# A change to a kernel

A Trainium2 kernel in raw Bass. Each change is traced through the code before it is run; then its result is given, and at the end why.

## The inputs

The reference program's inputs, by name, type and shape:

~~~text
x: float32 [6250, 256]
src: int32 [106250]
dst: int32 [106250]
edge_attr_2: float32 [106250, 2]
edge_attr_256: float32 [106250, 256]
L0_gnn_Wq: float32 [256, 256]
L0_gnn_bq: float32 [256]
L0_gnn_Wk: float32 [256, 256]
L0_gnn_bk: float32 [256]
L0_gnn_Wv: float32 [256, 256]
L0_gnn_bv: float32 [256]
L0_gnn_We: float32 [256, 256]
L0_gnn_Ws: float32 [256, 256]
L0_gnn_bs: float32 [256]
L1_gnn_W_forward: float32 [64, 256]
L1_gnn_W_reverse: float32 [64, 256]
L1_gnn_attn_forward: float32 [1, 4, 64]
~~~

## The kernel

This version passes the check below. Parts that the changes do not touch are left out, as marked.

~~~python
from contextlib import ExitStack
import concourse.bass as bass
from concourse import mybir
P = 128
N, E, D = 6250, 106250, 256
NT = (N + P - 1) // P
NPAD = NT * P
LAST_NODES = N - (NT - 1) * P
G = 8
ROWS = G * P
STEP = ROWS - 1
NG = (E - 1 + STEP - 1) // STEP
LAST_ROWS = E - (NG - 1) * STEP
PAD_DST = 8191.0
FAR = -1e38
TABW = 264
MSGW = TABW + 1
ALL_ROUNDS = ROWS // P
XP = (1, 3)
XCOLS = len(XP) * 2 * P
assert NG <= P and LAST_ROWS < ROWS and NG % 4 == 0
NRANK, DIDX, END, DIR0, DIR1 = range(5)
NF = 5
ALU = mybir.AluOpType
ACT = mybir.ActivationFunctionType
AX = mybir.AxisListType
F32 = mybir.dt.float32
I32 = mybir.dt.int32
def at_least(eng, sem, value):
    if isinstance(value, int) and value <= 0:
        return
    eng.wait_ge(sem, value)
def hold(eng, sem, value, passed):
    at_least(eng, sem, value)
    if not isinstance(value, int):
        eng.sem_inc(passed, 1)
def sweep(eng, body, first, last, stop, ways=2):
    for i in range(first):
        body(i, i % ways)
    with eng.Fori(first // ways, last // ways) as turn_:
        for k in range(ways):
            body(turn_ * ways + k, k)
    for i in range(last, stop):
        body(i, i % ways)
def uses(g, buf, per_use, ways=2):
    return (g - buf) * (per_use // ways) + per_use
class Scope:
    def __init__(self, nc, ctx):
        self.nc, self.ctx = nc, ctx
    def sb(self, name, shape, dt=F32):
        return self.ctx.enter_context(self.nc.sbuf_tensor(name, shape, dt))
    def ps(self, name, shape):
        return self.ctx.enter_context(self.nc.psum_tensor(name, shape, F32))
    def sem(self, name):
        return self.ctx.enter_context(self.nc.semaphore(name))
def prepare_edges(nc, keep, nodes, x, weights, src, dst, edge_attr_2, pen_d, off_d, tab0, tab1):
    with ExitStack() as ctx:
        m = Scope(nc, ctx)
        srci, dsti = m.sb("srci", [P, ROWS], I32), m.sb("dsti", [P, ROWS], I32)
        srcf, dstf, dstc = m.sb("srcf", [P, ROWS]), m.sb("dstf", [P, ROWS]), m.sb("dstc", [P, ROWS])
        dirs = m.sb("dirs", [P, ROWS, 2])
        cut = m.sb("cut", [P, ROWS + 1])
# ... lines 63 to 76 left out
        jobs = []
        for half in range(2):
            for k, a in floats.items():
                out = metaf[:, :, k * G + 4 * half:k * G + 4 * half + 4].rearrange("p g t -> p t g")
                jobs.append((a, half, out))
            for k, a in ((0, srcf[:, :]), (1, dstc[:, :])):
                out = ends[:, :, 4 * half:4 * half + 4, k].rearrange("p g t -> p t g")
                jobs.append((a, half, out))
        block = ctx.enter_context(nc.Block())
        @block.sync
# ... lines 87 to 114 left out
        def _(pool):
            pool.memset(ident[:, :], 0.0).then_inc(s_id, 1)
            pool.wait_ge(s_id, 1)
            pool.affine_select(out=ident[:, :], in_=ident[:, :], compare_op=ALU.not_equal, fill=1.0,
                               base=0, pattern=[[-1, P]], channel_multiplier=1).then_inc(s_id, 1)
            pool.iota(keep["iotai"][:, :], pattern=[[1, ROWS]], base=0, channel_multiplier=0).then_inc(s_id, 1)
            pool.iota(pcoli[:, :], pattern=[[0, 1]], base=0, channel_multiplier=1).then_inc(s_id, 1)
# ... lines 122 to 153 left out
            v.tensor_scalar(nrank[:, :], rank[:, :], -1.0, None, ALU.mult).then_inc(s_cols, 1)
            for n, (_, _, out) in enumerate(jobs):
                v.wait_ge(s_tr, n + 1)
                v.tensor_copy(out, pt[n % 2][:, 0:4 * NG].rearrange("p (t g) -> p t g", t=4)).then_inc(s_ev, 1)
            v.wait_ge(s_tr, len(jobs) + 1)
            v.tensor_reduce(topf[:, 0:1], pt[0][0:1, 0:NG], AX.X, ALU.max).then_inc(s_top, 1)
            v.wait_ge(s_top, 1)
            v.tensor_copy(topi[:, :], topf[:, 0:1]).then_inc(s_top, 1)
            v.tensor_copy(keep["low"][:, :], pt[0][0:1, P:P + NG]).then_inc(s_top, 1)
        @block.tensor
        def _(pe):
            pe.wait_ge(s_id, 2)
            pe.wait_ge(s_cols, 2)
            for n, (a, half, _) in enumerate(jobs):
                at_least(pe, s_ev, n - 1)
                for t in range(4):
                    lo = (4 * half + t) * P
                    last = pe.transpose(pt[n % 2][:, t * NG:(t + 1) * NG], a[0:NG, lo:lo + P], ident[0:NG, 0:NG])
                last.then_inc(s_tr, 1)
            pe.wait_ge(s_ev, len(jobs))
            pe.wait_ge(s_off, 3)
            pe.transpose(pt[0][0:1, P:P + NG], low[0:NG, :], ident[0:NG, 0:NG])
            pe.transpose(pt[0][0:1, 0:NG], span[0:NG, :], ident[0:NG, 0:NG]).then_inc(s_tr, 1)
WAYS = 4
def live_tile(i):
    return not isinstance(i, int) or 0 <= i < NT
def norm_sums(v, i, b, x, st, mv, q):
    v.bn_stats(st[b][:, :], x).then_inc(q["stats"], 1)
    hold(v, q["stats"], i + 1, q["passed"])
    v.bn_aggr(mv[b][:, :], st[b][:, :]).then_inc(q["mv"], 1)
def norm_factors(v, i, b, mv, nrm, q):
    v.wait_ge(q["root"], i + 1)
    v.reciprocal(nrm[b][:, 0:1], nrm[b][:, 2:3]).then_inc(q["recip"], 1)
    v.wait_ge(q["recip"], i + 1)
    v.scalar_tensor_tensor(out=nrm[b][:, 1:2], in0=mv[b][:, 0:1], scalar=-1.0, in1=nrm[b][:, 0:1],
                           op0=ALU.mult, op1=ALU.mult).then_inc(q["nrm"], 1)
def norm_root(a, i, b, mv, nrm, eps, q):
    a.wait_ge(q["mv"], i + 1)
    a.activation(nrm[b][:, 2:3], mv[b][:, 1:2], ACT.Sqrt, bias=eps[:, 0:1]).then_inc(q["root"], 1)
def norm_relu(a, i, b, x, h, nrm, q):
    hold(a, q["nrm"], i + 1, q["relu"])
    hold(a, q["turned"], i + 1 - WAYS, q["relu"])
    a.activation(h[b][:, :], x, ACT.Relu, bias=nrm[b][:, 1:2], scale=nrm[b][:, 0:1]).then_inc(q["h"], 1)
def turn(pe, i, b, h, hps, ident, q):
    pe.wait_ge(q["h"], i + 1)
    at_least(pe, q["hT"], i - 1)
    for k in range(2):
        last = pe.transpose(hps[b % 2][:, k * P:(k + 1) * P], h[b][:, k * P:(k + 1) * P], ident[:, :])
    last.then_inc(q["turned"], 1)
def copy_turned(a, i, b, hps, hT, q):
    a.wait_ge(q["turned"], i + 1)
    at_least(a, q["proj"], i + 1 - WAYS)
    a.activation(hT[b][:, :], hps[b % 2][:, 0:D], ACT.Copy).then_inc(q["hT"], 1)
def project_nodes(nc, keep, nodes, q_d, kv_d, skip_d):
    with ExitStack() as ctx:
        m = Scope(nc, ctx)
        X, W, bias = nodes["x"], nodes["W"], nodes["bias"]
        ways = range(WAYS)
        h = [m.sb(f"h{b}", [P, D]) for b in ways]
        hT = [m.sb(f"hT{b}", [P, D]) for b in ways]
        res = [m.sb(f"res{b}", [P, 4 * D]) for b in ways]
        st = [m.sb(f"st{b}", [P, 6]) for b in ways]
        mv = [m.sb(f"mv{b}", [P, 2]) for b in ways]
        nrm = [m.sb(f"nrm{b}", [P, 3]) for b in ways]
        eps = m.sb("eps", [P, 1])
        hps = [m.ps(f"hps{b}", [P, 512]) for b in range(2)]
        proj = [m.ps(f"proj{b}", [P, 4 * D]) for b in range(2)]
        q = {n: m.sem(f"n0_{n}") for n in ("passed", "relu", "stats", "mv", "root", "recip", "nrm", "h", "turned", "hT",
                                           "proj", "sum", "res", "scaled", "eps")}
        s_out = [m.sem(f"n0_out{b}") for b in ways]
        ident = keep["ident"]
        block = ctx.enter_context(nc.Block())
        @block.sync
        def _(sp):
            def store(i, b):
                sp.wait_ge(q["res"], i + 1)
                rows = bass.ds(i * P, P)
                sp.dma_start(q_d[rows, :], res[b][:, 0:D]).then_inc(s_out[b], 16)
                sp.dma_start(kv_d[rows, :], res[b][:, D:3 * D]).then_inc(s_out[b], 16)
                sp.dma_start(skip_d[rows, :], res[b][:, 3 * D:]).then_inc(s_out[b], 16)
            sweep(sp, store, WAYS, NT - 1, NT, WAYS)
            for b in ways:
                sp.wait_ge(s_out[b], 48 * ((NT + WAYS - 1 - b) // WAYS))
            sp.wait_ge(nodes["cleared"], 16 * (3 + len(XP)))
        @block.vector
        def _(v):
            v.memset(eps[:, :], 1e-5).then_inc(q["eps"], 1)
            def finish(i, b):
                v.wait_ge(q["proj"], i + 1)
                if not (isinstance(i, int) and i < WAYS):
                    v.wait_ge(s_out[b], uses(i, b, 48, WAYS) - 48)
                for k in range(2):
                    last = v.tensor_tensor(res[b][:, k * 512:(k + 1) * 512], proj[b % 2][:, k * 512:(k + 1) * 512],
                                           bias[:, k * 512:(k + 1) * 512], ALU.add)
                last.then_inc(q["sum"], 1)
                v.wait_ge(q["sum"], i + 1)
                v.tensor_tensor(res[b][:, 3 * D:], res[b][:, 3 * D:], X[:, i, :], ALU.add).then_inc(q["res"], 1)
            def step(i, b):
                if live_tile(i):
                    norm_sums(v, i, b, X[:, i, :], st, mv, q)
                if live_tile(i - 1):
                    norm_factors(v, i - 1, (b - 1) % WAYS, mv, nrm, q)
                if isinstance(i, int) and i == 1:
                    v.wait_ge(nodes["w"], 128)
                    v.tensor_scalar(W[:, :, 0:D], W[:, :, 0:D], 32.0 ** -0.5, None, ALU.mult)
                    v.tensor_scalar(bias[:, 0:D], bias[:, 0:D], 32.0 ** -0.5, None, ALU.mult).then_inc(q["scaled"], 1)
                    v.wait_ge(q["scaled"], 1)
                if live_tile(i - 3):
                    finish(i - 3, (b - 3) % WAYS)
            v.wait_ge(nodes["loaded"], 32)
            sweep(v, step, 2 * WAYS, NT - 1, NT + 3, WAYS)
        @block.scalar
        def _(a):
            a.wait_ge(q["eps"], 1)
            def step(i, b):
                if live_tile(i):
                    norm_root(a, i, b, mv, nrm, eps, q)
                if live_tile(i - 1):
                    norm_relu(a, i - 1, (b - 1) % WAYS, X[:, i - 1, :], h, nrm, q)
                if live_tile(i - 2):
                    copy_turned(a, i - 2, (b - 2) % WAYS, hps, hT, q)
            sweep(a, step, 2 * WAYS, NT - 1, NT + 2, WAYS)
        @block.tensor
        def _(pe):
            def project(i, b):
                pe.wait_ge(q["hT"], i + 1)
                at_least(pe, q["sum"], i - 1)
                for n in range(2):
                    for k in range(2):
                        last = pe.matmul(proj[b % 2][:, n * 512:(n + 1) * 512], hT[b][:, k * P:(k + 1) * P],
                                         W[:, k, n * 512:(n + 1) * 512], start=(k == 0), stop=(k == 1))
                last.then_inc(q["proj"], 1)
            def step(i, b):
                if live_tile(i):
                    turn(pe, i, b, h, hps, ident, q)
                if isinstance(i, int) and i == 1:
                    pe.wait_ge(q["scaled"], 1)
                if live_tile(i - 1):
                    project(i - 1, (b - 1) % WAYS)
            sweep(pe, step, 2 * WAYS, NT - 1, NT + 1, WAYS)
def edge_layer(nc, keep, layer, pen_d, tab, off_d=None, kv_d=None, q_d=None, edge_attr=None, We_d=None, fr_d=None):
    first = layer == 0
    H = 8 if first else 4
    C = D // 8 if first else 64
    PARTS = 4 if first else 2
    TP = G // PARTS
    FRW = 2 * (C + H)
    DEN = D
    with ExitStack() as ctx:
        m = Scope(nc, ctx)
        L = f"L{layer}_"
        two = range(2)
        if first:
            KV = [m.sb(f"{L}KV{b}", [P, G, 2 * D]) for b in two]
            Q = [m.sb(f"{L}Q{b}", [P, G, D]) for b in two]
            ea = [m.sb(f"{L}ea{b}", [P, G, D]) for b in two]
            eaT = [m.sb(f"{L}eaT{b}", [P, 4 * P]) for b in two]
            We = m.sb(f"{L}We", [P, 2, D])
            VAL = [m.sb(f"{L}VE{b}", [P, G, D]) for b in two]
            spread = [m.sb(f"{L}spread{b}", [P, XCOLS]) for b in two]
            Qn = [m.sb(f"{L}Qn{b}", [P, D]) for b in two]
            T = m.ps(f"{L}T", [P, 512])
            Qx = m.ps(f"{L}Qx", [P, 512])
            Ep = [m.ps(f"{L}E{b}", [P, 512]) for b in two]
        else:
            FR = [m.sb(f"{L}FR{b}", [P, G, FRW]) for b in two]
            VAL = [m.sb(f"{L}M{b}", [P, G, C + H]) for b in two]
        idx = [m.sb(f"{L}idx{b}", [P, G, 2], I32) for b in range(4)]
        alpha = [m.sb(f"{L}alpha{b}", [P, G, H]) for b in two]
        pen = [m.sb(f"{L}pen{b}", [H, ROWS + 1]) for b in two]
        fwd = m.sb(f"{L}fwd", [H, ROWS])
        top = [m.sb(f"{L}top{b}", [H, ROWS]) for b in two]
        dif = [m.sb(f"{L}dif{b}", [P, (G + 1) * H]) for b in two]
        far = m.sb(f"{L}far", [H, 1])
        wgt = [m.sb(f"{L}wgt{b}", [P, (G + 1) * H]) for b in two]
        msg = [m.sb(f"{L}msg{b}", [P, G, MSGW]) for b in two]
        mask = [m.sb(f"{L}mask{b}", [P, G, P]) for b in two]
        O = [m.sb(f"{L}O{b}", [P, TABW]) for b in two]
        node = [m.sb(f"{L}node{b}", [P, 1], I32) for b in two]
        opened = [m.sb(f"{L}open{b}", [1, DEN + H]) for b in two]
        carry = [m.sb(f"{L}carry{b}", [1, DEN + H]) for b in two]
        turned = m.ps(f"{L}aT", [P, ROWS])
        back = m.ps(f"{L}back", [P, 512])
        Op = m.ps(f"{L}Op", [P, 512])
        names = ["passed", "ve", "prod", "alpha", "fwd", "top", "dif", "aT", "back", "before", "wgt", "row0", "den",
                 "msg", "dist", "mask", "carry", "sum", "rows", "idx", "setup"]
        names += ["we", "kj", "t", "tT", "e", "apart", "spread", "qx"] if first else []
        s = {n: m.sem(L + n) for n in names}
        s_in = [[m.sem(f"{L}in{b}_{p}") for p in range(PARTS)] for b in two]
        s_ea = [m.sem(f"{L}ea_in{b}") for b in two] if first else None
        s_q = [m.sem(f"{L}q_in{b}") for b in two] if first else None
        s_pen = [m.sem(f"{L}pen_in{b}") for b in two]
        s_put = [m.sem(f"{L}put{b}") for b in two]
        def gathers_q(p, rounds):
            return first and (rounds > 1 or p not in XP)
        ident, metaf, ends, iota = keep["ident"], keep["metaf"], keep["ends"], keep["iota"]
        need_rounds = keep["top"]
        block = ctx.enter_context(nc.Block())
        def choose(eng, program):
            most = eng.value_load(need_rounds[0:1, 0:1])
            with eng.If(most < P):
                program(1)
            with eng.Else():
                program(ALL_ROUNDS)
        def live(i):
            return not isinstance(i, int) or 0 <= i < NG
        @block.sync
        def _(sp):
            if first:
                sp.dma_start(We[:, :, :], We_d.rearrange("(k p) n -> p k n", p=P)).then_inc(s["we"], 16)
            def spread_in(i, b):
                low = sp.value_load(keep["low"][0:1, bass.ds(i, 1)], min_val=0, max_val=NPAD - P)
                at_least(sp, s["qx"], len(XP) * (i - 1))
                sp.dma_start(spread[b][:, :], off_d[bass.ds(i, 1), :].to_broadcast([P, XCOLS])).then_inc(s_q[b], 16)
                sp.dma_start(Qn[b][:, :], q_d[bass.ds(low, P), :]).then_inc(s_q[b], 16)
            def step(i, b, rounds):
                if first and rounds == 1:
                    spread_in(i, b)
                if first:
                    at_least(sp, s["t"], 4 * (i - 1))
                    if isinstance(i, int) and i == NG - 1:
                        full = LAST_ROWS // P
                        lo = i * STEP
                        sp.dma_start(ea[b][:, 0:full, :], edge_attr[lo:lo + full * P, :].rearrange("(t p) d -> p t d", p=P)
                                     ).then_inc(s_ea[b], 16)
                        sp.dma_start(ea[b][0:LAST_ROWS % P, full, :], edge_attr[lo + full * P:E, :]).then_inc(s_ea[b], 16)
                    else:
                        sp.dma_start(ea[b][:, :, :], edge_attr[bass.ds(i * STEP, ROWS), :].rearrange(
                            "(t p) d -> p t d", p=P)).then_inc(s_ea[b], 16)
                at_least(sp, s["top"], i - 1)
                sp.dma_start(pen[b][:, :], pen_d[bass.ds(i, 1), :].to_broadcast([H, ROWS + 1])).then_inc(s_pen[b], 16)
            choose(sp, lambda rounds: sweep(sp, lambda i, b: step(i, b, rounds), 4, NG - 2, NG))
        @block.gpsimd
        def _(pool):
            def program(rounds):
                lag = 4 if rounds == 1 else 2
                def gather(i, k, p):
                    b, t0 = k % 2, p * TP
                    if p == 0:
                        hold(pool, s["idx"], i + 1, s["passed"])
                    hold(pool, s["alpha"], PARTS * (i - 2) + p + 1, s["passed"])
                    for t in range(t0, t0 + TP):
                        if first:
                            pool.indirect_dma_start(out=KV[b][:, t, :], out_offset=None, in_=kv_d,
                                                    in_offset=bass.IndirectOffsetOnAxis(ap=idx[k][:, t, 0:1], axis=0)
                                                    ).then_inc(s_in[b][p], 16)
                        if gathers_q(p, rounds):
                            pool.indirect_dma_start(out=Q[b][:, t, :], out_offset=None, in_=q_d,
                                                    in_offset=bass.IndirectOffsetOnAxis(ap=idx[k][:, t, 1:2], axis=0)
                                                    ).then_inc(s_in[b][p], 16)
                        if not first:
                            pool.indirect_dma_start(out=FR[b][:, t, :], out_offset=None, in_=fr_d,
                                                    in_offset=bass.IndirectOffsetOnAxis(ap=idx[k][:, t, 0:1], axis=0)
                                                    ).then_inc(s_in[b][p], 16)
                def put(g, b):
                    for r in range(rounds):
                        c = b if rounds == 1 else r % 2
                        hold(pool, s["rows"], rounds * g + r + 1, s["passed"])
                        pool.indirect_dma_start(out=tab, out_offset=bass.IndirectOffsetOnAxis(ap=node[c][:, 0:1], axis=0),
                                                in_=O[c][:, :], in_offset=None, bounds_check=N - 1, oob_is_err=False
                                                ).then_inc(s_put[c], 16)
                def step(i, k):
                    for p in range(PARTS):
                        if live(i):
                            gather(i, k, p)
                        if p == PARTS // 2 - 1 and live(i - lag):
                            put(i - lag, k % 2)
                sweep(pool, step, 4, NG - 4, NG + lag, 4)
                for c in range(2):
                    pool.wait_ge(s_put[c], 16 * rounds * NG // 2)
            choose(pool, program)
        @block.tensor
        def _(pe):
            if first:
                pe.wait_ge(s["we"], 16)
            def program(rounds):
                def attr_turn(i, b, p):
                    n = 4 * i + p
                    if p == 0:
                        pe.wait_ge(s_ea[b], uses(i, b, 16) + (16 if isinstance(i, int) and i == NG - 1 else 0))
                    at_least(pe, s["tT"], n)
                    for u in range(2):
                        for k in range(2):
                            last = pe.transpose(T[:, (2 * u + k) * P:(2 * u + k + 1) * P],
                                                ea[b][:, 2 * p + u, k * P:(k + 1) * P], ident[:, :])
                    last.then_inc(s["t"], 1)
                def attr_project(i, b, p):
                    n = 4 * i + p
                    pe.wait_ge(s["tT"], n + 1)
                    at_least(pe, s["ve"], n - 1)
                    for u in range(2):
                        for k in range(2):
                            last = pe.matmul(Ep[p % 2][:, u * D:(u + 1) * D], eaT[p % 2][:, (2 * u + k) * P:(2 * u + k + 1) * P],
                                             We[:, k, :], start=(k == 0), stop=(k == 1))
                    last.then_inc(s["e"], 1)
                def attrs(i, b, p):
                    if not first or not live(i):
                        return
                    attr_project(i, b, p)
                    if p < 3:
                        attr_turn(i, b, p + 1)
                    elif live(i + 1):
                        attr_turn(i + 1, 1 - b, 0)
                def spread_q(i, b, p):
                    if not first or rounds > 1 or not live(i):
                        return
                    at_least(pe, s["spread"], i + 1)
                    k = XP.index(p)
                    at_least(pe, s["prod"], 4 * i + XP[k - 1] + 1 if k else 4 * (i - 1) + XP[-1] + 1)
                    for u in range(2):
                        lo = (2 * k + u) * P
                        last = pe.matmul(Qx[:, u * D:(u + 1) * D], spread[b][:, lo:lo + P], Qn[b][:, :], start=True, stop=True)
                    last.then_inc(s["qx"], 1)
                def scores_turn(g, b):
                    pe.wait_ge(s["alpha"], PARTS * (g + 1))
                    at_least(pe, s["fwd"], g)
                    for t in range(G):
                        last = pe.transpose(turned[0:H, t * P:(t + 1) * P], alpha[b][:, t, :], ident[:, :])
                    last.then_inc(s["aT"], 1)
                def scores_back(g, b):
                    hold(pe, s["dif"], g, s["passed"])
                    hold(pe, s["top"], g + 1, s["passed"])
                    for t in range(G):
                        pe.transpose(back[:, t * H:(t + 1) * H], top[b][:, t * P:(t + 1) * P], ident[0:H, 0:H])
                    before = far[:, :] if isinstance(g, int) and g == 0 else top[1 - b][:, STEP:ROWS]
                    pe.transpose(back[0:1, G * H:(G + 1) * H], before, ident[0:H, 0:H]).then_inc(s["back"], 1)
                def run_sums(g, b, half):
                    if rounds > 1:
                        tiles = range(G if half == 0 else 0)
                    else:
                        tiles = range(half * G // 2, (half + 1) * G // 2)
                    for r in range(rounds if tiles else 0):
                        c = b if rounds == 1 else r % 2
                        if 0 in tiles:
                            if r == 0:
                                pe.wait_ge(s["msg"], g + 1)
                                pe.wait_ge(s["den"], g + 1)
                            pe.wait_ge(s["mask"], rounds * g + r + 1)
                            at_least(pe, s["rows"], rounds * g + r)
                        for t in tiles:
                            last = pe.matmul(Op[:, 0:MSGW], mask[c][:, t, :], msg[b][:, t, :], start=(t == 0),
                                             stop=(t == G - 1))
                            if t == G // 2 and not (isinstance(g, int) and g == 0):
                                pe.wait_ge(s["carry"], g)
                                pe.matmul(Op[:, 0:DEN + H], mask[c][0:1, 0, :], carry[b][:, :], start=False, stop=False)
                        if G - 1 in tiles:
                            last.then_inc(s["sum"], 1)
                def step(i, b):
                    attrs(i, b, 0)
                    if live(i - 1):
                        scores_turn(i - 1, 1 - b)
                    attrs(i, b, 1)
                    spread_q(i, b, XP[0])
                    if live(i - 2):
                        run_sums(i - 2, b, 0)
                    attrs(i, b, 2)
                    spread_q(i, b, XP[1])
                    if live(i - 1):
                        scores_back(i - 1, 1 - b)
                    attrs(i, b, 3)
                    if live(i - 2):
                        run_sums(i - 2, b, 1)
                if first:
                    attr_turn(0, 0, 0)
                sweep(pe, step, 4, NG - 2, NG + 2)
            choose(pe, program)
        @block.scalar
        def _(a):
            def program(rounds):
                def attr_copy(i, b, p):
                    n = 4 * i + p
                    a.wait_ge(s["t"], n + 1)
                    at_least(a, s["e"], n - 1)
                    a.activation(eaT[p % 2][:, :], T[:, :], ACT.Copy).then_inc(s["tT"], 1)
                def indices(i, k):
                    if live(i):
                        a.activation(idx[k][:, :, :], ends[:, i, :, :], ACT.Copy).then_inc(s["idx"], 1)
                def weights(g, b):
                    a.wait_ge(s["dif"], g + 1)
                    at_least(a, s["msg"], g - 1)
                    at_least(a, s["carry"], g - 2)
                    a.activation(wgt[b][:, 0:G * H], dif[b][:, 0:G * H], ACT.Exp)
                    a.activation(wgt[b][0:1, G * H:], dif[b][0:1, G * H:], ACT.Exp).then_inc(s["wgt"], 1)
                def side_columns(g, b):
                    at_least(a, s["sum"], rounds * (g - 1))
                    a.activation(msg[b][:, :, TABW:MSGW], metaf[:, g, DIDX * G:(DIDX + 1) * G].unsqueeze(2), ACT.Copy)
                    a.wait_ge(s["wgt"], g + 1)
                    at_least(a, s["row0"], g)
                    a.activation(msg[b][:, :, DEN:DEN + H], wgt[b][:, 0:G * H].rearrange("p (t h) -> p t h", h=H),
                                 ACT.Copy).then_inc(s["den"], 1)
                def rows(g, b, r):
                    c = b if rounds == 1 else r % 2
                    a.wait_ge(s["sum"], rounds * g + r + 1)
                    if rounds == 1:
                        if not (isinstance(g, int) and g < 2):
                            a.wait_ge(s_put[c], uses(g, b, 16) - 16)
                    else:
                        at_least(a, s_put[c], 16 * (4 * g + r // 2))
                    if r == 0:
                        at_least(a, s["carry"], g - 1)
                        a.activation(opened[b][:, :], Op[0:1, 0:DEN + H], ACT.Copy)
                    a.activation(node[c][:, :], Op[:, TABW:MSGW], ACT.Copy, bias=PAD_DST)
                    a.activation(O[c][:, :], Op[:, 0:TABW], ACT.Copy).then_inc(s["rows"], 1)
                def spread_masks(i, b):
                    if rounds > 1 or not live(i):
                        return
                    a.wait_ge(s_q[b], uses(i, b, 32))
                    a.activation(spread[b][:, :], spread[b][:, :], ACT.Abs, bias=keep["pcol"][:, 0:1]).then_inc(s["apart"], 1)
                    a.wait_ge(s["apart"], i + 1)
                    a.activation(spread[b][:, :], spread[b][:, :], ACT.Relu, bias=1.0, scale=-1.0).then_inc(s["spread"], 1)
                def masks(g, b, half=None):
                    for r in range(rounds):
                        c = b if rounds == 1 else r % 2
                        n = rounds * g + r
                        if half != 1:
                            hold(a, s["sum"], n - 1, s["passed"])
                        for t in range(G // 2 if half == 1 else 0, G // 2 if half == 0 else G):
                            last = a.activation(mask[c][:, t, :], iota[:, r * P:(r + 1) * P], ACT.Abs,
                                                bias=metaf[:, g, NRANK * G + t:NRANK * G + t + 1])
                        if half == 0:
                            return
                        last.then_inc(s["dist"], 1)
                        a.wait_ge(s["dist"], n + 1)
                        a.activation(mask[c][:, :, :], mask[c][:, :, :], ACT.Relu, bias=1.0, scale=-1.0
                                     ).then_inc(s["mask"], 1)
                        if rounds > 1:
                            rows(g, b, r)
                def step0(i, k):
                    b = k % 2
                    if live(i):
                        attr_copy(i, b, 1)
                    if live(i - 2) and rounds == 1:
                        masks(i - 2, b, 1)
                    if live(i - 2):
                        side_columns(i - 2, b)
                    if live(i):
                        attr_copy(i, b, 2)
                    if live(i - 2) and rounds > 1:
                        masks(i - 2, b)
                    if live(i):
                        attr_copy(i, b, 3)
                    if live(i - 1):
                        weights(i - 1, 1 - b)
                    indices(i + 2, (k + 2) % 4)
                    if live(i + 1):
                        attr_copy(i + 1, 1 - b, 0)
                    spread_masks(i + 1, 1 - b)
                    if live(i - 2) and rounds == 1:
                        rows(i - 2, b, 0)
                    if live(i - 1) and rounds == 1:
                        masks(i - 1, 1 - b, 0)
                def step1(i, k):
                    b = k % 2
                    if live(i - 2):
                        side_columns(i - 2, b)
                    if live(i - 1):
                        weights(i - 1, 1 - b)
                    indices(i + 2, (k + 2) % 4)
                    if live(i - 1) and rounds == 1:
                        masks(i - 1, 1 - b)
                    if live(i - 2):
                        if rounds > 1:
                            masks(i - 2, b)
                        else:
                            rows(i - 2, b, 0)
                indices(0, 0)
                indices(1, 1)
                if first:
                    attr_copy(0, 0, 0)
                    spread_masks(0, 0)
                sweep(a, step0 if first else step1, 4, NG - 4, NG + 2, 4)
            if first:
                assert DEN + H == TABW
            choose(a, program)
        @block.vector
        def _(v):
            v.memset(far[:, :], FAR).then_inc(s["setup"], 1)
            v.wait_ge(s["setup"], 1)
            def program(rounds):
                def form0(i, b, p):
                    n, ts = 4 * i + p, slice(2 * p, 2 * p + 2)
                    e = Ep[p % 2][:, :].rearrange("p (t d) -> p t d", t=2)
                    v.wait_ge(s["e"], n + 1)
                    v.wait_ge(s_in[b][p], uses(i, b, 16 * TP * (2 if gathers_q(p, rounds) else 1)))
                    v.tensor_tensor(KV[b][:, ts, 0:D], KV[b][:, ts, 0:D], e, ALU.add).then_inc(s["kj"], 1)
                    at_least(v, s["msg"], i - 1)
                    v.tensor_tensor(VAL[b][:, ts, :], KV[b][:, ts, D:], e, ALU.add).then_inc(s["ve"], 1)
                    v.wait_ge(s["kj"], n + 1)
                    if gathers_q(p, rounds):
                        qs = Q[b][:, ts, :]
                    else:
                        qs = Qx[:, :].rearrange("p (t d) -> p t d", t=2)
                        v.wait_ge(s["qx"], len(XP) * i + XP.index(p) + 1)
                    v.tensor_tensor(Q[b][:, ts, :], qs, KV[b][:, ts, 0:D], ALU.mult).then_inc(s["prod"], 1)
                    v.wait_ge(s["prod"], n + 1)
                    at_least(v, s["aT"], i - 1)
                    at_least(v, s["dif"], i - 1)
                    v.tensor_reduce(alpha[b][:, ts, :], Q[b][:, ts, :].rearrange("p t (h c) -> p t h c", c=C),
                                    AX.X, ALU.add).then_inc(s["alpha"], 1)
                def form1(i, b, p):
                    n, ts, w = 2 * i + p, slice(p * TP, p * TP + TP), C + H
                    v.wait_ge(s_in[b][p], uses(i, b, 16 * TP))
                    for k, d in enumerate((DIR0, DIR1)):
                        part = FR[b][:, ts, k * w:(k + 1) * w]
                        amount = metaf[:, i, d * G + p * TP:d * G + p * TP + TP].unsqueeze(2).to_broadcast([P, TP, w])
                        last = v.tensor_tensor(part, part, amount, ALU.mult)
                    last.then_inc(s["prod"], 1)
                    v.wait_ge(s["prod"], n + 1)
                    at_least(v, s["msg"], i - 1)
                    v.tensor_tensor(VAL[b][:, ts, :], FR[b][:, ts, 0:w], FR[b][:, ts, w:], ALU.add).then_inc(s["ve"], 1)
                    v.wait_ge(s["ve"], n + 1)
                    at_least(v, s["aT"], i - 1)
                    at_least(v, s["dif"], i - 1)
                    sc = VAL[b][:, ts, C:]
                    v.scalar_tensor_tensor(out=alpha[b][:, ts, :], in0=sc, scalar=0.2, in1=sc, op0=ALU.mult,
                                           op1=ALU.max).then_inc(s["alpha"], 1)
                def scans(g, b):
                    before = far[:, 0:1] if isinstance(g, int) and g == 0 else top[1 - b][:, STEP:ROWS]
                    v.wait_ge(s_pen[b], uses(g, b, 16))
                    v.wait_ge(s["aT"], g + 1)
                    at_least(v, s["top"], g)
                    v.tensor_tensor_scan(fwd[:, :], pen[b][:, 0:ROWS], turned[0:H, :], before, ALU.add, ALU.max
                                         ).then_inc(s["fwd"], 1)
                    v.wait_ge(s["fwd"], g + 1)
                    at_least(v, s["back"], g)
                    v.tensor_tensor_scan(top[b][:, ::-1], pen[b][:, ROWS:0:-1], fwd[:, ::-1], FAR, ALU.add, ALU.max
                                         ).then_inc(s["top"], 1)
                def differences(g, b):
                    v.wait_ge(s["back"], g + 1)
                    at_least(v, s["wgt"], g - 1)
                    v.tensor_copy(dif[b][0:1, G * H:], back[0:1, G * H:(G + 1) * H]).then_inc(s["before"], 1)
                    v.tensor_tensor(dif[b][:, 0:G * H], alpha[b][:, :, :].rearrange("p t h -> p (t h)"),
                                    back[:, 0:G * H], ALU.subtract)
                    if not first:
                        at_least(v, s["sum"], rounds * (g - 1))
                        v.tensor_tensor(msg[b][:, :, DEN + H:DEN + 2 * H], back[:, 0:G * H].rearrange(
# ... lines 690 to 694 left out
                def carried(g, b):
                    if isinstance(g, int) and g == 0:
                        return
                    v.wait_ge(s["rows"], rounds * (g - 1) + 1)
                    v.wait_ge(s["wgt"], g + 1)
                    at_least(v, s["sum"], rounds * (g - 1))
                    f = wgt[b][0:1, G * H:(G + 1) * H]
                    v.tensor_tensor(carry[b][:, 0:DEN].rearrange("p (h c) -> p h c", c=C),
                                    opened[1 - b][:, 0:DEN].rearrange("p (h c) -> p h c", c=C),
                                    f.unsqueeze(2).to_broadcast([1, H, C]), ALU.mult)
                    v.tensor_tensor(carry[b][:, DEN:], opened[1 - b][:, DEN:], f, ALU.mult).then_inc(s["carry"], 1)
                def messages(g, b):
# ... lines 707 to 712 left out
                    v.wait_ge(s["ve"], PARTS * (g + 1))
                    if first:
                        val = VAL[b][:, :, :].rearrange("p t (h c) -> p t h c", c=C)
                    else:
                        val = VAL[b][:, :, 0:C].unsqueeze(2).to_broadcast([P, G, H, C])
                    v.tensor_tensor(msg[b][:, :, 0:DEN].rearrange("p t (h c) -> p t h c", c=C), val, w4, ALU.mult
                                    ).then_inc(s["msg"], 1)
                form = form0 if first else form1
                def step(i, b):
                    order = [0, 1, "scans", None, 2, "dif", 3] if first else ["scans", None, 0, "dif", 1]
                    for what in order:
                        if what is None:
# ... lines 725 to 738 left out
def between(nc, keep, x1, skip_d, tab0, Wf, Wr, attn, fr_d):
    H, C = 8, 32
    F, H1 = 64, 4
    FW = F + H1
    with ExitStack() as ctx:
# ... lines 744 to 748 left out
        W = m.sb("Wfr", [P, 2, 2 * FW])
        inv = m.sb("b_inv", [P, NT, H])
        A = m.sb("b_A", [P, NT, TABW])
# ... lines 752 to 769 left out
        def _(sp):
            for half, ts in enumerate(halves):
                rows = slice(ts.start * P, ts.stop * P)
                sp.dma_start(A[:, ts, :], tab0[rows, :].rearrange("(t p) d -> p t d", p=P)).then_inc(s_in[half], 16)
                sp.dma_start(x1[:, ts, :], skip_d[rows, :].rearrange("(t p) d -> p t d", p=P)).then_inc(s_in[half], 16)
                if half == 0:
                    for n, w in enumerate((Wf, Wr)):
                        sp.dma_start(wrows[:, n, :], w).then_inc(q["w"], 16)
                    sp.dma_start(arow[:, :], attn.rearrange("a h f -> (a h) f")).then_inc(q["w"], 16)
            def store(i, b):
                hold(sp, q["fr"], i + 1, q["passed"])
                sp.dma_start(fr_d[bass.ds(i * P, P), :], fr[b][:, :]).then_inc(s_fr[b], 16)
# ... lines 782 to 785 left out
        def _(pool):
            def scale(i):
                acc = A[:, i, 0:D].rearrange("p (h c) -> p h c", c=C)
                pool.tensor_tensor(acc, acc, inv[:, i, :].unsqueeze(2).to_broadcast([P, H, C]), ALU.mult
                                   ).then_inc(q["scaled"], 1)
            for half, ts in enumerate(halves):
                pool.wait_ge(q["inv"], 2 * half + 2)
                with pool.Fori(ts.start, ts.stop) as i:
                    scale(i)
        @block.vector
        def _(v):
# ... lines 797 to 800 left out
            v.tensor_copy(W[:, :, :].rearrange("p k n -> p (k n)"), wps[:, 0:4 * FW]).then_inc(q["preped"], 1)
            for half, ts in enumerate(halves):
                v.wait_ge(s_in[half], 32)
                v.tensor_scalar(inv[:, ts, :], A[:, ts, D:D + H], 1e-16, None, ALU.add).then_inc(q["inv"], 1)
                v.wait_ge(q["inv"], 2 * half + 1)
                v.reciprocal(inv[:, ts, :], inv[:, ts, :]).then_inc(q["inv"], 1)
            def step(i, b):
                if live_tile(i):
                    v.wait_ge(q["scaled"], i + 1)
                    v.tensor_tensor(x1[:, i, :], x1[:, i, :], A[:, i, 0:D], ALU.add).then_inc(q["x1"], 1)
                    hold(v, q["x1"], i + 1, q["passed"])
                    norm_sums(v, i, b, x1[:, i, :], st, mv, q)
                if live_tile(i - 1):
                    norm_factors(v, i - 1, (b - 1) % WAYS, mv, nrm, q)
# ... lines 815 to 818 left out
            def copy_rows(i, b):
                a.wait_ge(q["proj"], i + 1)
                if not (isinstance(i, int) and i < WAYS):
                    a.wait_ge(s_fr[b], uses(i, b, 16, WAYS) - 16)
                a.activation(fr[b][:, :], proj[b % 2][:, 0:2 * FW], ACT.Copy).then_inc(q["fr"], 1)
            def step(i, b):
                if live_tile(i):
                    norm_root(a, i, b, mv, nrm, eps, q)
                if live_tile(i - 1):
                    norm_relu(a, i - 1, (b - 1) % WAYS, x1[:, i - 1, :], h, nrm, q)
                if live_tile(i - 2):
                    copy_turned(a, i - 2, (b - 2) % WAYS, hps, hT, q)
                if live_tile(i - 3):
                    copy_rows(i - 3, (b - 3) % WAYS)
            sweep(a, step, 2 * WAYS, NT - 1, NT + 3, WAYS)
        @block.tensor
        def _(pe):
# ... lines 836 to 838 left out
            for k in range(2):
                for n in range(2):
                    at = (2 * k + n) * FW
                    half = wrows[:, n, k * P:(k + 1) * P]
                    pe.transpose(wps[:, at:at + F], half, ident[0:F, 0:F])
                    last = pe.matmul(wps[:, at + F:at + FW], half, acol[:, :], start=True, stop=True)
            last.then_inc(q["prep"], 1)
            pe.wait_ge(q["preped"], 2)
            def project(i, b):
                pe.wait_ge(q["hT"], i + 1)
                at_least(pe, q["fr"], i - 1)
                for k in range(2):
                    last = pe.matmul(proj[b % 2][:, 0:2 * FW], hT[b][:, k * P:(k + 1) * P], W[:, k, :],
                                     start=(k == 0), stop=(k == 1))
                last.then_inc(q["proj"], 1)
            def step(i, b):
                if live_tile(i):
                    turn(pe, i, b, h, hps, ident, q)
                if live_tile(i - 1):
                    project(i - 1, (b - 1) % WAYS)
            sweep(pe, step, 2 * WAYS, NT - 1, NT + 1, WAYS)
def finish(nc, keep, x1, tab1, out):
    H, C = 4, 64
    PER = 7
    chunks = [slice(t, min(t + PER, NT)) for t in range(0, NT, PER)]
    with ExitStack() as ctx:
        m = Scope(nc, ctx)
        A = m.sb("f_A", [P, NT, TABW])
# ... lines 867 to 877 left out
        block = ctx.enter_context(nc.Block())
        def add(eng, c, done):
            eng.wait_ge(q["prod"], c + 1)
            eng.tensor_tensor(A[:, chunks[c], 0:D], A[:, chunks[c], 0:D], x1[:, chunks[c], :], ALU.add
                              ).then_inc(done, 1)
        @block.sync
        def _(sp):
# ... lines 885 to 888 left out
            for c, ts in enumerate(chunks):
                sp.wait_ge(q["odd"] if c % 2 else q["even"], c // 2 + 1)
                full = min(ts.stop, NT - 1)
                sp.dma_start(out[ts.start * P:full * P, :].rearrange("(t p) d -> p t d", p=P),
# ... lines 893 to 899 left out
        def _(pool):
            for c in range(1, len(chunks), 2):
                add(pool, c, q["odd"])
        @block.tensor
        def _(pe):
            pe.wait_ge(q["col"], 1)
            pe.transpose(ps[0:H, 0:P], mcol[:, :], ident[:, :]).then_inc(q["colT"], 1)
            pe.wait_ge(q["diag"], 1)
            pe.matmul(ps[:, P:P + H], ones[:, :], diag[:, :], start=True, stop=True).then_inc(q["g"], 1)
        @block.scalar
        def _(a):
            a.wait_ge(q["sub"], 1)
            a.activation(w[:, :, :], w[:, :, :], ACT.Exp).then_inc(q["exp"], 1)
        @block.vector
        def _(v):
            DEN, MAX = A[:, :, D:D + H], A[:, :, D + H:TABW]
# ... lines 916 to 942 left out
def build(nc, x, src, dst, edge_attr_2, edge_attr_256, Wq, bq, Wk, bk, Wv, bv, We, Ws, bs, Wf, Wr, attn, out):
    def scratch(name, shape):
        return nc.dram_tensor(name, shape, F32, kind="Internal").ap()
# ... lines 946 to 948 left out
    pen_d, off_d = scratch("pen_d", [NG, ROWS + 1]), scratch("off_d", [NG, XCOLS])
    with ExitStack() as ctx:
        m = Scope(nc, ctx)
        keep = {
# ... lines 953 to 960 left out
        }
        with ExitStack() as inner:
            n = Scope(nc, inner)
            nodes = {"x": n.sb("x_all", [P, NT, D]), "W": n.sb("Wqkvs", [P, 2, 4 * D]), "bias": n.sb("bias4", [P, 4 * D]),
# ... lines 965 to 975 left out
_INS = ["x", "src", "dst", "edge_attr_2", "edge_attr_256", "L0_gnn_Wq", "L0_gnn_bq", "L0_gnn_Wk", "L0_gnn_bk",
        "L0_gnn_Wv", "L0_gnn_bv", "L0_gnn_We", "L0_gnn_Ws", "L0_gnn_bs", "L1_gnn_W_forward", "L1_gnn_W_reverse",
        "L1_gnn_attn_forward"]
def kernel(**inputs):
# ... lines 980 to 985 left out
    for name in _INS:
        a = _np.ascontiguousarray(inputs[name])
        arrays[f"in_{name}_dram"] = a
        args.append(nc.dram_tensor(f"in_{name}_dram", a.shape, _mybir.dt.from_np(a.dtype), kind="ExternalInput").ap())
    args.append(nc.dram_tensor("out_0_dram", [N, D], F32, kind="ExternalOutput").ap())
# ... lines 991 to 994 left out
~~~

## The check

Each version is built for the chip and then run in the instruction-level simulator with its race detector on. The run must end, and the outputs must be finite and agree with the reference within bounds. A version can fail by a data race, a semaphore race, a deadlock, NaN or inf, wrong values, a read of memory that it has not written, or a refusal by the build. The simulator fills memory that was never written with NaN and refuses most reads of bytes that still belong to an earlier tile. The race detector takes semaphore waits and drains, with what follows from them, as order. Queue order serves between TensorE's matmuls and transposes, except in the row-tile case below; on another engine it does not order a compute instruction's write after an earlier compute instruction's read, whatever the distance. It also counts as data races, when nothing orders them, two engines on one PSUM bank and 32-partition quadrant, reads included; two matmuls from different row tiles of one tiling mode into one bank and quadrant; and two Pool instructions in which different Q7 cores both read or both write the same 16 partitions, the cores being counted from each operand's start partition. A wait on an engine's compute instruction covers its earlier compute instructions. Most reads of SBUF or PSUM bytes last written under another tensor's name are refused, padding included.

## Change 1, to the kernel above

~~~diff
--- before.py
+++ after.py
@@ -351,7 +351,7 @@
         block = ctx.enter_context(nc.Block())
         def choose(eng, program):
             most = eng.value_load(need_rounds[0:1, 0:1])
-            with eng.If(most < P):
+            with eng.If(most < 1):
                 program(1)
             with eng.Else():
                 program(ALL_ROUNDS)
@@ -479,7 +479,7 @@
                     pe.transpose(back[0:1, G * H:(G + 1) * H], before, ident[0:H, 0:H]).then_inc(s["back"], 1)
                 def run_sums(g, b, half):
                     if rounds > 1:
-                        tiles = range(G if half == 0 else 0)
+                        tiles = range(G if half == (0 if first else 1) else 0)
                     else:
                         tiles = range(half * G // 2, (half + 1) * G // 2)
                     for r in range(rounds if tiles else 0):
~~~

### Trace

1. The diff.
   - Hunk 1, `choose`: `most < P` becomes `most < 1`. It selects `program(1)` or `program(8)` on every engine in both layers.
   - Hunk 2, `run_sums`: for `rounds > 1`, layer 0 keeps all 8 tiles at half 0, while layer 1 moves them to half 1. It touches bank `Op`, `mask`, `msg`, `carry` and the semaphores `sum`, `rows`, `mask`, `carry`, `msg`, `den`. No buffer grows.

2. Which program runs? `topf` is a maximum over `span`. With about 17 edges per node, a group of 1024 rows spans dozens of nodes, so `most` is at least 1 and every engine takes `program(8)`. All engines load the same word, so they agree. Both programs were already built.

3. Can layer 1 stall? PE step i is now `scores_turn(i-1)`, `scores_back(i-1)`, `run_sums(i-2)`. Scalar step i is `side_columns(i-2)`, `weights(i-1)`, `masks(i-2)` with `rows`. `weights(i-1)` waits for `dif` >= i, which needs `back` from `scores_back(i-1)`. With sums at half 0, PE would wait for `mask` 8(i-2)+1 before issuing that transpose: a cycle. At half 1, `scores_back` comes first, so hunk 2 removes it. At i=2: back(0) and dif(0) were met in step 1; back(1), dif(1), weights(1), masks(0), sums(0) follow.

4. Vector and Pool in layer 1. Vector's order is scans, None, form 0, dif, form 1. Form 0 of i needs `gather(i,0)`, issued before `put(i-2)`. `dif(i-1)` additionally waits for `sum` >= 8(i-2), which is groups up to i-3, finished by PE in step i-1. `gather(i,1)` follows `put(i-2)`; form 1 comes after dif. No cycle appears in the printed lines. At the end, i=NG+1=105 runs sums(103) at half 1 after a dead `scores_back`.

5. Layer 0 under 8 rounds. Scalar runs `attr_copy(i,1)`, side columns, `attr_copy(i,2)`, `masks(i-2)`, `attr_copy(i,3)`, then `weights(i-1)`. PE reaches `run_sums(i-2,b,0)` after `attrs(i,b,1)`, which issued turn(i,2), so `t` = 4i+3 is available. `project(i,1)` wants `ve` >= 4i, all of group i-1; its gathers 2 and 3 follow put(i-3), already served. Form 2 of i follows put(i-2), whose rows come before `weights(i-1)`. It closes without a cycle.

6. Rounds on shared buffers. For n=8g+r, `masks` holds `sum` >= n-1, so run n-2, the last user of `mask[r%2]`, is complete. PE waits for `rows` >= n before overwriting `Op`, so Scalar has read it; Scalar waits for `sum` >= n+1. The Trainium skill's PSUM page makes such a bank a collision hazard between engines; these two waits alternate them.

7. Puts. `rows` waits for `s_put[c]` >= 16*(4g + r//2). For g=0: r=0,1 need none, r=2 needs 16. For g=50, r=7: 16*203, exactly the earlier uses of c=1. Thus at most one scatter per slot is in flight. The final wait is 16*8*104//2 = 6656, equal to 4*104*16.

8. Carry. Each round waits for `carry` >= g and adds through edge 0's own mask row, so only the round holding its rank receives it. `carried(g)` needs `rows` >= 8(g-1)+1, the round 0 that wrote `opened`. Overwriting `opened[b]` waits for `carry` >= g-1; overwriting `carry[b]` waits for `sum` >= 8(g-1). Both cover the older reader.

9. Values in the extra rounds. Ranks absent from the group give zero in `Op`, hence node 8191, beyond `bounds_check=N - 1` with `oob_is_err=False`: dropped. The real ranks sit in round 0 with the same arithmetic.

10. Query gathers. `gathers_q` is now true for all four parts; Vector waits for 64 per use, matching 2 tiles times 2 gathers times 16. `Q` reuse is held by `alpha` 4(i-2)+p+1. Group 103 has 881 rows, so padding in tiles 6 and 7 now uses `dstc`, whose computation is left out (prepare_edges); a separate index copy beside `dstf` exists, and no printed line puts it out of range. `q_d` has NPAD rows, all stored.

11. Index reuse: `indices(i+2)` overwrites the slot of i-2. `weights(i-1)` before it waits for dif(i-1), which follows forms of i-1 and the completed gathers of i-2. The parts of `messages` and vector `step` left out are not judged.

12. Weighing. The fallback is slower but ordered and gives the same sums. The riskiest access is the repeated write of `Op` and `mask` in layer 1 at its new place, closed by `at_least(pe, s["rows"], rounds * g + r)` and `hold(a, s["sum"], n - 1, ...)`. The forecast is a pass, with residual doubt over unseen lines.

Verdict before the run: it passes the check (chance of passing: 84 in 100).

### Result

The version passed the check.

## Why change 1 passed

A near version deadlocked:

~~~text
DeadlockException: Deadlock detected!
simulate(): machine quiescent with 55 timeline(s) still parked — deadlock:
  core 0 I-10678: parked on SemWait { wait: SyncWait { sync_type: semaphore, id: 220, ant_name: Some("L1_rows"), wait_mode: sem_ge_imm, wait_value: Some(1), wait_reg: None }, receive_overhead_ns: 8 }
  core 0 I-11817: parked on SemWait { wait: SyncWait { sync_type: semaphore, id: 217, ant_name: Some("L1_mask"), wait_mode: sem_ge_imm, wait_value: Some(1), wait_reg: None }, receive_overhead_ns: 29 }
[cut]
~~~

From that version to this one:

~~~diff
--- before.py
+++ after.py
@@ -480,5 +480,5 @@
                 def run_sums(g, b, half):
                     if rounds > 1:
-                        tiles = range(G if half == 0 else 0)
+                        tiles = range(G if half == (0 if first else 1) else 0)
                     else:
                         tiles = range(half * G // 2, (half + 1) * G // 2)
~~~

Sending this input to `program(8)` could most easily break in layer 1. There Scalar step i runs `weights(i-1)` before `masks(i-2)`. `weights` waits for `dif`, and `dif` needs `back`, which PE issues in `scores_back(i-1)`.

`range(G if half == (0 if first else 1) else 0)` puts layer 1's sums in the second half, after `scores_back(i-1, 1 - b)`. At i=2, `back` and `dif` can reach 2. Scalar then passes `weights(1)`, and `masks(0)` raises `mask`.

In the near version, `half == 0` put `run_sums(0, b, 0)` before `scores_back(1, 1 - b)`. PE waited for `mask` 1, Scalar for `dif` 2, and Vector for `back` 2. The message shows `L1_mask` parked at 1, which fits PE's wait. `L1_rows` at 1 fits Pool's `put(0)`; Vector's `carried(1)` has the same wait, but it also waits for `wgt` 2 and so must come after `differences(1)`, where Vector is held. The message names no engine.

Layer 0 may keep half 0 because `step0` calls `masks(i - 2, b)` before `weights(i - 1, 1 - b)`. The original kernel held the same layer 1 order but, under `most < P`, this input evidently took `program(1)`, where `step1` calls `masks(i - 1, 1 - b)`, so `masks(0)` is made in step 1, before `weights(1)`, and PE's wait for it in step 2 can be met.

The deciding rule comes from the code: an engine's queue is in order, so a blocked wait holds back the transpose behind it.

The trace in hindsight. Step 3 decided it: it found the layer 1 cycle at half 0 and its removal at half 1. 

Step 2 rested on a guess about the data and on an unprinted `span`. The near version's deadlock supports it, since its one differing line acts only for `rounds > 1`. Steps 4, 10 and 11 leaned partly on left-out lines: Vector's `step` and `dstc`. The pass settles those doubts for this input in the simulator; a chip run is not run.

To carry over. When a change makes a multi-round branch live, trace each engine's order in each layer separately. Check that no PE wait for masks stands before the transpose that Scalar needs before it can make those masks.
